# A change to a kernel

A Trainium2 kernel in raw Bass. Each change is traced through the code before it is run; then its result is given, and at the end why.

## The inputs

From the reference program:

~~~python
kernel_name = 'mk_flamingo_gated_d4_seqx_r8_c74a87'
~~~

The reference program's inputs, by name, type and shape:

~~~text
x: float32 [16, 128, 256]
ctx_2048: float32 [16, 128, 256]
mask_BxS2_bk0: bool [16, 128]
g_xattn: float32 [4]
g_ffn: float32 [4]
L0_xattn_decay: float32 []
L0_xattn_W_in: float32 [256, 256]
L0_xattn_b_in: float32 [256]
L0_xattn_W_out: float32 [256, 256]
L0_xattn_b_out: float32 [256]
L0_xattn_gamma: float32 [256]
L0_xattn_beta: float32 [256]
L0_ffn_weight: float32 [256, 256]
L0_ffn_scale_weight: float32 [256]
L0_ffn_bias: float32 [256]
L1_ffn_router_w: float32 [16, 256]
L1_ffn_w_gate: float32 [16, 256, 176]
L1_ffn_w_up: float32 [16, 256, 176]
L1_ffn_w_down: float32 [16, 176, 256]
L1_ffn_sh_gate: float32 [256, 704]
L1_ffn_sh_up: float32 [256, 704]
L1_ffn_sh_down: float32 [704, 256]
L1_ffn_sh_gate_w: float32 [256, 1]
L2_xattn_Wq: float32 [256, 256]
L2_xattn_Wk: float32 [256, 256]
L2_xattn_Wv: float32 [256, 256]
L2_ffn_wa: float32 [256, 16]
L2_ffn_rg: float32 [16, 256, 128]
L2_ffn_rgb: float32 [16, 128]
L2_ffn_rw1: float32 [16, 256, 128]
L2_ffn_rb1: float32 [16, 128]
L2_ffn_rw2: float32 [16, 128, 256]
L2_ffn_rb2: float32 [16, 256]
L2_ffn_sg: float32 [2, 256, 128]
L2_ffn_sgb: float32 [2, 128]
L2_ffn_sw1: float32 [2, 256, 128]
L2_ffn_sb1: float32 [2, 128]
L2_ffn_sw2: float32 [2, 128, 256]
L2_ffn_sb2: float32 [2, 256]
L3_xattn_gamma: float32 []
L3_ffn_gate_weight: float32 [16, 256]
L3_ffn_expert_bias: float32 [16]
L3_ffn_gate_proj: float32 [16, 128, 256]
L3_ffn_up_proj: float32 [16, 128, 256]
L3_ffn_down_proj: float32 [16, 256, 128]
L3_ffn_shared_gate: float32 [128, 256]
L3_ffn_shared_up: float32 [128, 256]
L3_ffn_shared_down: float32 [256, 128]
~~~

## The kernel

This version passes the check below. Parts that the changes do not touch are left out, as marked.

~~~python
import itertools
from contextlib import ExitStack
import concourse.bass as bass
from concourse import mybir
F32 = mybir.dt.float32
BF16 = mybir.dt.bfloat16
I32 = mybir.dt.int32
U8 = mybir.dt.uint8
ALU = mybir.AluOpType
ACT = mybir.ActivationFunctionType
AX = mybir.AxisListType
ds = bass.ds
P = 128
NB = 16
# ... lines 15 to 21 stand in the diff
FILL = -3.0e38
BARRED = -2.9e38
TAKEN = -3.2e38
LN_EPS = 1e-5
ROUTED = -(-((4 * NB * P + NE * (P - 1)) // P) // 8) * 8
PACKED = (("g_xattn", 4), ("g_ffn", 4), ("decay", 1), ("l0_bin", C), ("l0_gamma", D), ("l0_beta", D),
          ("l0_bout", D), ("l0_win", C * D), ("l0_wout", C * D), ("l0_scale", D), ("l0_bias", D), ("l0_w", C * D),
          ("l1_router", C * 17), ("l2_router", C * 16), ("l3_router", C * 16), ("l3_gamma", 1), ("l3_ebias", 16),
          ("l2_sb", 2 * C), ("l2_wq", C * D), ("l2_wk", C * D), ("l2_wv", C * D))
CHUNKED = ("l0_win", "l0_wout", "l0_w", "l1_router", "l2_router", "l3_router", "l2_wq", "l2_wk", "l2_wv")
class Chain:
    def __init__(self, eng, sem, base=0):
        self.eng, self.sem, self.base, self.n = eng, sem, base, 0
    def __call__(self, ins):
        ins.then_inc(self.sem, 1)
        self.n += 1
        self.eng.wait_ge(self.sem, self.base + self.n)
        return ins
def flat(ap):
    return ap.rearrange("p a b -> p (a b)")
class At:
    def __init__(self, k, j=None, steps=NB // 2 - 1):
        self.k, self.j, self.steps = k, j, steps
        self.u = k % 2
    def count(self, each, plus=0):
        if self.j is None:
            return self.k * each + plus
        return self.j * (2 * each) + (self.k * each + plus)
    def of(self, view):
        view = view[:]
        if self.j is None:
            return view[:, self.k:self.k + 1]
        lo = self.k - self.k % 2
        dims = "abcd"[:len(view.shape) - 2]
        pairs = view[:, lo:lo + 2 * self.steps].rearrange(f"p (j u) {' '.join(dims)} -> p j u {' '.join(dims)}", u=2)
        return pairs[:, ds(self.j, 1), self.k % 2]
def each_of_four(eng, body):
    with eng.Fori(0, NB // 4) as j:
        for u in range(4):
            def part(view, u=u):
                names = "abcd"[:len(view.shape) - 2]
                dims = " ".join(names)
                return view[:].rearrange(f"p (j u) {dims} -> p j u {dims}", u=4)[:, ds(j, 1), u]
            body(part)
def each_batch(eng, body):
    body(None, At(0), At(1))
    with eng.Fori(0, NB // 2 - 1) as j:
        body(At(0, j), At(1, j), At(2, j))
        body(At(1, j), At(2, j), At(3, j))
    body(At(NB - 2), At(NB - 1), None)
def each_batch_far(eng, body):
    steps = NB // 2 - 2
    body(None, At(0), At(1), At(2))
    with eng.Fori(0, steps) as j:
        body(*(At(k, j, steps) for k in range(4)))
        body(*(At(k, j, steps) for k in range(1, 5)))
    body(*(At(k) for k in range(NB - 4, NB)))
    body(At(NB - 3), At(NB - 2), At(NB - 1), None)
    body(At(NB - 2), At(NB - 1), None, None)
def build(nc, io):
    with ExitStack() as top:
        _build(nc, io, top)
def _build(nc, io, top):
    def sb(name, shape, dt=F32, at=None):
        return (at or top).enter_context(nc.sbuf_tensor(name, shape, dt))
    WEIGHTS = 20 * C * 2 * 176 + 16 * 2 * D + 6 * D
    bank = [top.enter_context(nc.psum_tensor(f"bank{i}", [P, 512], F32)) for i in range(8)]
    x = sb("x", [P, NB, D])
    xn_wide = sb("xn_wide", [P, NB, W])
    xn = xn_wide[:, :, 0:D]
    ctx = sb("ctx", [P, NB, D])
    ctxT = sb("ctxT", [P, NB, C, P])
    weights = sb("weights", [P, WEIGHTS])
    ident = sb("ident", [P, P])
    ones = sb("ones", [P, P])
    neg_half = sb("neg_half", [P, 64])
    stats = sb("stats", [P, NB, 6])
    var = sb("var", [P, 2, NB])
    nmean = sb("nmean", [P, NB])
    offset = sb("offset", [P, NB])
# ... lines 102 to 106 left out
    xs_wide = sb("xs_wide", [P, 2, W])
# ... lines 108 to 140 left out
    def write_zeros(eng, first, end):
        of_block = slots_in.rearrange("(t p) d -> p t d", p=P)
        for e in range(first, end):
            eng.dma_start(of_block[:, e * NB:(e + 1) * NB, :], xs_wide[:, 0:1, :].broadcast_to([P, NB, W])
# ... lines 145 to 186 left out
        nc.vector.tensor_tensor(var[:, 0, :], stats[:, :, 1], stats[:, :, 4], ALU.subtract).then_inc(own, 1)
        nc.vector.tensor_tensor(var[:, 1, :], stats[:, :, 2], stats[:, :, 5], ALU.add).then_inc(own, 1)
        dve.wait_ge(own, 3)
        nc.vector.tensor_tensor(var[:, 0, :], var[:, 0, :], var[:, 0, :], ALU.mult).then_inc(own, 1)
        nc.vector.tensor_scalar(var[:, 1, :], var[:, 1, :], 1.0 / D, LN_EPS, ALU.mult, ALU.add).then_inc(own, 1)
        nc.vector.tensor_scalar(nmean[:], nmean[:], -0.5, None, ALU.mult).then_inc(own, 1)
        dve.wait_ge(own, 6)
        nc.vector.scalar_tensor_tensor(var[:, 1, :], var[:, 0, :], 0.25, var[:, 1, :], ALU.mult,
                                       ALU.add).then_inc(var_ready, 1)
        dve.wait_ge(rstd_ready, 1)
    def finish_pool(pool, var_ready, rstd_ready):
        pool.wait_ge(var_ready, 1)
        nc.gpsimd.tensor_tensor(rstd[:], var[:, 1, :], neg_half[:, 0:NB], ALU.pow).then_inc(rstd_ready, 1)
    def norm_tile(out, src, t):
        return nc.vector.tensor_scalar(out, t.of(src).rearrange("p a d -> p (a d)"),
                                       t.of(nmean[:]), t.of(rstd[:]), ALU.add, ALU.mult)
    def setup_and_decay(measure, root, stats_ready, rooted, zeroed):
        with ExitStack() as st:
            sem = lambda n: nc.alloc_semaphore(f"l0a_{n}")
            x_in = [sem(f"x_in{i}") for i in range(4)]
            ctx_in = [sem(f"ctx_in{i}") for i in range(4)]
            (cleared, gates_ready, own, cw_ready, based, beta_added, sums_done, sumT_ready, in_done, inT_ready,
             s_done, s_copied, spread, summed, g_ready, x_ready, w_ready) = (
                sem(n) for n in ("cleared", "gates", "own", "cw", "based", "beta", "sums", "sumT", "in", "inT",
                                 "s", "sc", "spread", "summed", "g", "x", "w"))
            numbers_i = sb("numbers_i", [P, ROUTED], I32, st)
            lanes_i = sb("lanes_i", [P, 4], I32, st)
            base_i = sb("base_i", [P, NE], I32, st)
            token_i = sb("token_i", [P, NB, 4], I32, st)
            spare_i = sb("spare_i", [P, 8], I32, st)
            K = sb("K", [P, 1], F32, st)
            powers, kbc = (row_space[:, 3 * D + i * P:3 * D + i * P + P] for i in range(2))
            cw = sb("cw", [P, 2], F32, st)
            centre = sb("centre", [P, C + 1], F32, st)
            bb = sb("bb", [P, C], F32, st)
            sumT = sb("sumT", [P, C, NB], F32, st)
            inT = sb("inT", [P, C, NB], F32, st)
            gg = row_space[:, 0:2 * D].rearrange("p (i d) -> p i d", i=2)
            summary = row_space[0:NB, 2 * D:3 * D]
            first = sum(n for _, n in PACKED[:[k for k, _ in PACKED].index("l0_scale")])
            quarter = lambda i: slice(4 * i, 4 * i + 4)
            w = small["l0_w"]
            block = st.enter_context(nc.Block())
            @block.sync
            def _(sp):
                for i in range(4):
                    sp.dma_start(x[:, quarter(i)], io["x"][:, quarter(i)]).then_inc(x_in[i], 16)
                for i in range(4):
                    sp.dma_start(ctx[:, quarter(i)], io["ctx"][:, quarter(i)]).then_inc(ctx_in[i], 16)
                sp.dma_start(ctxT[:], io["ctxT"]).then_inc(ctxT_loaded, 16)
                load_experts(sp, 1)
            @block.scalar
            def _(act):
                act.dma_start(pack[:, 0:first], io["pack"][:, 0:first]).then_inc(pack_loaded, 16)
                act.dma_start(pack[:, first:], io["pack"][:, first:]).then_inc(late_loaded, 16)
                act.dma_start(small["mask"][:], io["mask"]).then_inc(rest_loaded, 16)
                act.dma_start(small["l2_b2"][:], io["l2_b2"]).then_inc(rest_loaded, 16)
                act.wait_ge(pack_loaded, 16)
                nc.scalar.activation(K[:], small["decay"], ACT.Exp, scale=-1.0).then_inc(gates_ready, 1)
                nc.scalar.activation(tg_x[:], small["g_xattn"], ACT.Tanh).then_inc(gates_ready, 1)
                nc.scalar.activation(tg_f[:], small["g_ffn"], ACT.Tanh).then_inc(gates_ready, 1)
                act.wait_ge(late_loaded, 16)
                act.wait_ge(gates_ready, 3)
                nc.scalar.mul(small["l0_bias"], small["l0_bias"], tg_f[:, 0:1])
                nc.scalar.mul(small["l0_scale"], small["l0_scale"], tg_f[:, 0:1]).then_inc(w_ready, 1)
                act.wait_ge(s_done, 1)
                nc.scalar.copy(summary, bank[1][0:NB, D:2 * D]).then_inc(s_copied, 1)
            @block.gpsimd
            def _(pool):
                nc.gpsimd.memset(ident[:], 0.0).then_inc(cleared, 1)
                nc.gpsimd.memset(ones[:], 1.0).then_inc(cleared, 1)
                nc.gpsimd.memset(neg_half[:], -0.5).then_inc(cleared, 1)
                pool.iota(numbers_i[:], pattern=[[1, ROUTED]], base=0, channel_multiplier=0).then_inc(cleared, 1)
                pool.iota(lanes_i[:], pattern=[[0, 4]], base=1, channel_multiplier=1).then_inc(cleared, 1)
                pool.iota(base_i[:], pattern=[[NB * P, NE]], base=1, channel_multiplier=0).then_inc(cleared, 1)
                pool.iota(token_i[:], pattern=[[4 * P, NB], [1, 4]], base=-int(FAR), channel_multiplier=4
                          ).then_inc(cleared, 1)
                pool.iota(spare_i[:], pattern=[[P, 8]], base=4 * NB * P - int(FAR), channel_multiplier=1
                          ).then_inc(cleared, 1)
                pool.wait_ge(cleared, 8)
                nc.gpsimd.affine_select(out=ident[:], in_=ident[:], compare_op=ALU.not_equal, fill=1.0, base=0,
                                        pattern=[[-1, P]], channel_multiplier=1).then_inc(cleared, 1)
                nc.gpsimd.memset(xs_wide[:], 0.0)
                nc.gpsimd.tensor_copy(numbers[:], numbers_i[:])
                for i in range(4):
                    nc.gpsimd.tensor_scalar(lanes[:, i:i + 1], lanes_i[:, i:i + 1], TAG * i, None, ALU.add)
                nc.gpsimd.tensor_copy(expert_base[:], base_i[:])
                nc.gpsimd.tensor_copy(token_rows[:], token_i[:])
                nc.gpsimd.tensor_copy(spare_rows[:], spare_i[:])
                root(pool, 0)
                root(pool, 1)
                pool.wait_ge(own, 9)
                for b in range(NB):
                    pool.wait_ge(based, b + 1)
                    nc.gpsimd.tensor_tensor(x[:, b, :], x[:, b, :], gg[:, 1, :], ALU.add).then_inc(beta_added, 1)
                pool.wait_ge(w_ready, 1)
                for c in range(C):
                    nc.gpsimd.tensor_tensor(w[:, c, :], w[:, c, :], small["l0_scale"], ALU.mult)
                for b in range(NB):
                    pool.wait_ge(stats_ready, NB + b + 1)
                    nc.gpsimd.tensor_tensor(xn[:, b, :], xn[:, b, :], gg[:, 0, :], ALU.mult).then_inc(g_ready, 1)
                    if b == 8:
                        root(pool, 2)
                for i in (3, 4, 5):
                    root(pool, i)
            @block.vector
            def _(dve):
                def moments_of_x(b):
                    if b % 4 == 0:
                        dve.wait_ge(x_in[b // 4], 16)
                    nc.vector.bn_stats(stats[:, b, :], x[:, b, :]).then_inc(stats_ready, 1)
                for b in range(8):
                    moments_of_x(b)
                measure(dve, 0)
                step = Chain(dve, own)
                dve.wait_ge(gates_ready, 1)
                step(nc.vector.tensor_scalar(K[:], K[:], 1.0, None, ALU.add))
                step(nc.vector.reciprocal(K[:], K[:]))
                dve.wait_ge(cleared, 9)
                step(nc.vector.tensor_scalar(kbc[:], ones[:], K[:], None, ALU.mult))
                step(nc.vector.tensor_tensor_scan(powers[:], kbc[:], ident[:], 0.0, ALU.mult, ALU.add))
                step(nc.vector.tensor_reduce(cw[:, 0:1], powers[:], AX.X, ALU.add))
                step(nc.vector.tensor_scalar(cw[:, 0:1], cw[:, 0:1], 1.0 / P, None, ALU.mult))
                dve.sem_inc(cw_ready, 1)
                for b in range(8, NB):
                    moments_of_x(b)
                measure(dve, 1)
                dve.wait_ge(gates_ready, 3)
                step(nc.vector.tensor_scalar(gg[:, 0, :], small["l0_gamma"], tg_x[:, 0:1], None, ALU.mult))
                step(nc.vector.tensor_scalar(gg[:, 1, :], small["l0_beta"], tg_x[:, 0:1], None, ALU.mult))
                for b in range(NB):
                    if b % 8 == 0:
                        dve.wait_ge(rooted, 2 * (b // 8) + 2)
                    if b == 8:
                        step(nc.vector.memset(bb[:], 0.0))
                    nc.vector.tensor_scalar(xn[:, b, :], x[:, b, :], nmean[:, b:b + 1], rstd[:, b:b + 1], ALU.add,
                                            ALU.mult).then_inc(based, 1)
                wout, bout = small["l0_wout"], small["l0_bout"]
                step(nc.vector.tensor_reduce(centre[:, 0:C], wout, AX.X, ALU.add))
                step(nc.vector.tensor_reduce(centre[:, C:C + 1], bout, AX.X, ALU.add))
                step(nc.vector.tensor_scalar(centre[:], centre[:], -1.0 / D, None, ALU.mult))
                for c in range(C):
                    step(nc.vector.tensor_scalar(wout[:, c, :], wout[:, c, :], centre[:, c:c + 1], None, ALU.add))
                step(nc.vector.tensor_scalar(bout, bout, centre[:, C:C + 1], None, ALU.add))
                dve.wait_ge(sums_done, 1)
                nc.vector.tensor_copy(sumT[:], bank[0][:, 0:32].rearrange("p (b c) -> p c b", c=C)).then_inc(sumT_ready, 1)
                step(nc.vector.tensor_copy(cw[:, 1:2], bank[0][:, 32:33]))
                step(nc.vector.tensor_scalar(bb[:], small["l0_bin"], cw[:, 1:2], None, ALU.mult))
                dve.wait_ge(in_done, 1)
                for c in range(C):
                    nc.vector.tensor_scalar(inT[:, c, :], bank[1][:, c * NB:(c + 1) * NB], bb[:, c:c + 1], None,
                                            ALU.add).then_inc(inT_ready, 1)
                dve.wait_ge(based, NB)
                def moments_of_sum(b):
                    dve.wait_ge(summed, b + 1)
                    nc.vector.bn_stats(stats[:, b, :], xn[:, b, :]).then_inc(stats_ready, 1)
                    if b % 8 == 7:
                        measure(dve, 2 + b // 8)
                def moments_after(b):
                    dve.wait_ge(x_ready, b + 1)
                    nc.vector.bn_stats(stats[:, b, :], x[:, b, :]).then_inc(stats_ready, 1)
                    if b % 8 == 7:
                        measure(dve, 4 + b // 8)
                for b in range(NB):
                    dve.wait_ge(spread, b + 1)
                    nc.vector.tensor_tensor(xn[:, b, :], xn[:, b, :], bank[2 + b % 6][:, 0:D], ALU.add).then_inc(summed, 1)
# ... lines 353 to 619 left out
    def many_heads(tiles, scattered):
        H, HD, G, W, N = 32, 8, 4, 32, 8
        carve = carver()
        with ExitStack() as st:
# ... lines 624 to 643 left out
            v = [carve([P, C, G * 4, W]) for _ in range(2)]
# ... lines 645 to 677 left out
            def _(pool):
# ... lines 679 to 698 left out
                def scatter(t, i):
                    if (t, i) == (0, 0):
                        pool.wait_ge(placed, 2)
                    pool.indirect_dma_start(out=slots_in, in_=xn_wide[:, t, :], in_offset=None,
# ... lines 703 to 734 left out
            def _(pe):
# ... lines 736 to 758 left out
                def values(b, c):
# ... lines 760 to 764 left out
                    for g in range(G):
                        for j in range(4):
                            last = nc.tensor.matmul(PV[W * j:W * j + W, g * P:(g + 1) * P],
                                                    v[b % 2][:, c, 4 * g + j, :], e[:, G * c + g, j, :],
                                                    start=(c == 0 and g == 0), stop=(c == C - 1),
                                                    skip_group_check=True, tile_position=(0, W * j))
# ... lines 771 to 813 left out
                        nc.tensor.matmul(T[:, D + NE:D + NE + n_counts], rt["before"], flat(chosen), start=True,
                                         stop=True)
# ... lines 816 to 1029 left out
    def channel_heads(rt, scattered):
        H, HD, L = 8, 16, D
        G, N, AHEAD, SB, TB = 4, 8, 14, 3, 3
        carve = carver()
        with ExitStack() as st:
# ... lines 1035 to 1078 left out
            def _(pool):
# ... lines 1080 to 1101 left out
                nc.gpsimd.tensor_copy(xn_wide[:, :, D + 4:D + 8], token_rows[:]).then_inc(marked, 1)
# ... lines 1103 to 1126 left out
                def scatter(t, i):
                    if i == 0 and t in (0, FIRST):
                        pool.wait_ge(placed, 2 if t == 0 else 4)
                    pool.indirect_dma_start(out=slots_in, in_=xn_wide[:, t, :], in_offset=None,
# ... lines 1131 to 1169 left out
                    nc.tensor.matmul(T[:, L + NE:L + NE + n], rt["before"][:], flat(chosen), start=True, stop=True)
# ... lines 1171 to 1510 left out
    def place_tokens(layer, dve, step, rt, t0, t1, counted, PRE, CNT, placed):
# ... lines 1512 to 1535 left out
        nc.vector.tensor_scalar(xn_wide[:, sl, D:D + 4], best[:, sl, 0:4], TAG * layer, None, ALU.add).then_inc(placed, 1)
# ... lines 1537 to 1591 left out
    def mixture(layer, rt, carve, t0, scattered, late=0):
# ... lines 1593 to 1597 left out
        U = 4 if layer == 1 else 8
        turns = total // U - 1
# ... lines 1600 to 1602 left out
        with ExitStack() as st:
# ... lines 1604 to 1606 left out
            loaded = [sem(f"loaded{i}") for i in range(U)]
            stored = [sem(f"stored{i}") for i in range(U)]
# ... lines 1609 to 1618 left out
            xg2 = routed_space([P, U - 2, W])
            y = routed_space([P, U, D])
# ... lines 1621 to 1625 left out
            xg = [xs_wide[:, 0:1], xs_wide[:, 1:2]] + [xg2[:, i:i + 1] for i in range(U - 2)]
# ... lines 1627 to 1647 left out
            class Tile:
# ... lines 1649 to 1654 left out
                def count(self, plus=1):
                    return self.c + plus if self.j is None else self.j * U + (self.c + plus)
                def count_dma(self, plus=1):
                    turn = (self.c // U + plus) * 16
                    return turn if self.j is None else self.j * 16 + turn
                def of(self, view):
                    if self.j is None:
                        return view[:, self.c:self.c + 1]
                    lo = self.c - self.c % U
                    names = " ".join("abcd"[:len(view.shape) - 2])
                    v = view[:, lo:lo + U * turns].rearrange(f"p (j u) {names} -> p j u {names}", u=U)
                    return v[:, ds(self.j, 1), self.c % U]
            def each_step(eng, step):
                for c in range(U):
                    step(Tile(c))
                with eng.Fori(0, turns) as j:
                    for c in range(U, 2 * U):
# ... lines 1672 to 1675 left out
            def _(pool):
                if layer < 3:
                    make_before(pool, rt, tri_ready)
                if layer == 1:
                    nc.gpsimd.tensor_copy(xn_wide[:, :, D + 4:D + 8], token_rows[:]).then_inc(marked, 1)
# ... lines 1681 to 1683 left out
                for t in range(t0 - late // k, NB):
                    if t in [g[0] for g in groups]:
                        pool.wait_ge(placed, 2 * [g[0] for g in groups].index(t) + 2)
                    for i in range(k):
                        pool.indirect_dma_start(out=slots_in, in_=xn_wide[:, t, :], in_offset=None,
                                                out_offset=bass.IndirectOffsetOnAxis(ap=row_in[:, t, i:i + 1], axis=0)
                                                ).then_inc(scattered, 16)
                for n in range(total):
                    pool.wait_ge(y_copied, n + 3)
                    pool.wait_ge(places, n + 1)
                    pool.indirect_dma_start(out=slots_out, in_=y[:, n % U, :], in_offset=None,
                                            out_offset=bass.IndirectOffsetOnAxis(ap=y_rows[:, n % U:n % U + 1], axis=0)
                                            ).then_inc(stored[n % U], 16)
            @block.sync
            def _(sp):
# ... lines 1699 to 1702 left out
                def load(n):
                    sp.reg_load(held, n.of(tile_block))
                    at = sp.snap(held, min_val=0, max_val=NE * NB - 1)
                    if n.j is not None:
                        sp.wait_ge(turned, n.count(1 - U))
                        sp.wait_ge(picked, n.count(1 - U))
                    sp.dma_start(xg[n.c % U], blocks[:, ds(at, 1)]).then_inc(loaded[n.c % U], 16)
                sp.wait_ge(tiles_listed, 1)
                sp.wait_ge(scattered, 16 * NB * k)
                for c in range(U):
                    load(Tile(c))
                with sp.Fori(0, turns) as j:
                    for c in range(U, 2 * U):
                        load(Tile(c, j))
            @block.tensor
            def _(pe):
# ... lines 1719 to 1797 left out
                    nc.tensor.matmul(PRE[g].rearrange("p t e -> p (t e)"), rt["before"][:], flat(chosen), start=True,
                                     stop=True)
# ... lines 1800 to 1823 left out
                def turn_x(n):
                    pe.wait_ge(loaded[n.c % U], n.count_dma())
                    for c in range(C):
                        last = nc.tensor.transpose(XT[n.c % 2][:, c * P:(c + 1) * P],
                                                   xg[n.c % U][:, 0, c * P:(c + 1) * P], ident[:])
# ... lines 1829 to 1925 left out
            def _(dve):
# ... lines 1927 to 1954 left out
                        of, n = slice(*groups[g]), groups[g][1] - groups[g][0]
                        dve.wait_ge(act_done, 2 * g + 2)
                        step(nc.vector.tensor_scalar(row[:, 1, of], row[:, 1, of], 1.0, None, ALU.add))
                        step(nc.vector.reciprocal(row[:, 1, of], row[:, 1, of]))
                        step(nc.vector.tensor_scalar(comb[:, of, NE], row[:, 1, of], tg_f[:, 1:2], None, ALU.mult))
                        yield
                        step(nc.vector.tensor_reduce(row[:, 0, of], prob[:, of, 0:NE], AX.X, ALU.add))
                        step(nc.vector.reciprocal(row[:, 0, of], row[:, 0, of]))
                        step(nc.vector.tensor_tensor(prob[:, of, 0:NE], prob[:, of, 0:NE],
                                                     row[:, 0, of].unsqueeze(2).broadcast_to([P, n, NE]), ALU.mult))
                        yield
                        return
                    step(nc.vector.memset(comb[:, :, NE:20], 1.0))
                    step(nc.vector.tensor_scalar(comb[:, :, NE:20], comb[:, :, NE:20], tg_f[:, layer:layer + 1], None,
                                                 ALU.mult))
                    yield
                    if layer == 2:
                        yield from sigmoid_scores(step, rt, t0, NB)
                    else:
                        yield from bias_scores(step, rt, t0, NB)
                        yield from best_groups(step, rt, t0, NB)
                def choosing(g):
                    yield from scores(g)
                    yield from choose(layer, dve, step, rt, *groups[g], sel_ready)
                def placing(g):
                    yield from place_tokens(layer, dve, step, rt, *groups[g], (counted, g + 1), PRE[g], CNT[g], placed)
                    yield from share_out(layer, step, rt, *groups[g])
                    if g == len(groups) - 1:
                        yield from list_tiles(layer, dve, step, rt)
                        yield from weigh_rows(layer, dve, step, rt)
                        dve.sem_inc(tiles_listed, 1)
                choice, placement = ([part(g) for g in range(len(groups))] for part in (choosing, placing))
                def shared_hidden(n):
                    p, i = chunks[n]
                    wide = D if i < whole else P
                    dve.wait_ge(sh_gated, n + 1)
                    up = s_GU[n % 3][:, wide:2 * wide]
                    part = sh_h4[:, n % ring, 0:wide]
                    if layer == 2:
                        nc.vector.scalar_tensor_tensor(part, up, small["l2_sb"][:, C + i:C + i + 1], part, ALU.add,
                                                       ALU.mult).then_inc(sh_h, 1)
                    else:
                        nc.vector.tensor_tensor(part, part, up, ALU.mult).then_inc(sh_h, 1)
                def shared_add(t):
                    if layer == 2:
                        nc.vector.scalar_tensor_tensor(x[:, t, :], xn[:, t, :], tg_f[:, 2:3], x[:, t, :], ALU.mult,
                                                       ALU.add).then_inc(sh_based, 1)
                        dve.wait_ge(sh_based, t + 1)
                    dve.wait_ge(sh_used, pieces * (t // 2 + 1))
                    nc.vector.scalar_tensor_tensor(x[:, t, :], s_Y[t % 2][:, 0:D], comb[:, t, NE:NE + 1], x[:, t, :],
                                                   ALU.mult, ALU.add).then_inc(sh_added, 1)
                for n in range(len(chunks) + 3):
                    if n >= 3 and chunks[n - 3][1] == pieces - 1:
                        for u in range(2):
                            shared_add(2 * chunks[n - 3][0] + u)
                    if not fronted and 1 <= n <= NB - ahead:
                        take_logits(ahead + n - 1)
                    if n < len(chunks):
                        shared_hidden(n)
                    if not fronted and n == NB - ahead:
                        below_largest(1)
                    g = sum(n >= start for start in starts) - 1
                    for _ in range(pace):
                        next(choice[g] if n < count_at[g] else placement[g], None)
                    if n + 1 == count_at[g]:
                        for _ in choice[g]:
                            pass
                    if n + 1 in starts:
                        for _ in placement[g]:
                            pass
                for _ in placement[-1]:
                    pass
                def hidden(n):
                    dve.wait_ge(sg_ready, n.count())
                    nc.vector.tensor_tensor(h[:, n.c % 2, :], h[:, n.c % 2, :], GU[n.c % 2][:, I:2 * I],
                                            ALU.mult).then_inc(h_ready, 1)
                def copy_y(n):
                    dve.wait_ge(y_ready, n.count())
                    if n.j is not None or n.c >= U:
                        dve.wait_ge(stored[n.c % U], n.count_dma(0))
                    nc.vector.tensor_copy(y[:, n.c % U, :], Y[n.c % 2][:, 0:D]).then_inc(y_copied, 1)
                def pick(n):
                    dve.wait_ge(loaded[n.c % U], n.count_dma())
                    marks = xg[n.c % U][:, 0, D:W]
                    nc.vector.scalar_tensor_tensor(found[:, n.c % 2, :], marks[:, 0:4], n.of(own_slot), marks[:, 4:8],
                                                   ALU.is_equal, ALU.mult).then_inc(picked, 1)
                def add_up(n):
                    dve.wait_ge(picked, n.count())
                    nc.vector.tensor_reduce(place[:, n.c % 4:n.c % 4 + 1], found[:, n.c % 2, :], AX.X,
                                            ALU.add).then_inc(totalled, 1)
                def put(n):
                    u = n.c % U
                    dve.wait_ge(totalled, n.count())
                    nc.vector.tensor_scalar(y_rows[:, u:u + 1], place[:, n.c % 4:n.c % 4 + 1], spare_rows[:, u:u + 1],
                                            FAR, ALU.min, ALU.add).then_inc(places, 1)
                def tile_step(n):
                    for part, n in ((hidden, n - 1), (pick, n - 1), (copy_y, n - 3), (add_up, n - 1), (put, n - 3)):
                        if n.there():
                            part(n)
                each_step(dve, tile_step)
                for i in range(U):
                    dve.wait_ge(stored[i], total // U * 16)
    def combine(layer):
        n = shape_of(layer)[0]
        sets = 4 if layer == 2 else NB
        with ExitStack() as st:
            sem = lambda n: nc.alloc_semaphore(f"c{layer}_{n}")
            block = st.enter_context(nc.Block())
            carve = carver(layer)
            space = xn_wide[:].rearrange("p t d -> p (t d)")
            if layer == 3:
                space = weights[:]
            rows = [space[:, i * 4 * D:i * 4 * D + n * D].rearrange("p (i d) -> p i d", d=D) for i in range(sets)]
            of_token = slots_out[0:NB * P * 4].rearrange("(t p i) d -> p t i d", p=P, i=4)
            if layer == 2:
                E = MOE[layer]["E"]
                cT = carve([E, 2, P])
                c_turned, cT_ready, b_ready, b_added = (sem(n) for n in ("ct", "cT", "b", "ba"))
                CT, BIAS = bank[4:6], bank[6:8]
                @block.tensor
                def _(pe):
                    def turn(t):
                        nc.tensor.transpose(CT[t % 2][0:E, 0:P], comb[:, t, 0:E], ident[:]).then_inc(c_turned, 1)
                    turn(0)
                    for t in range(NB):
                        if t + 1 < NB:
                            turn(t + 1)
                        pe.wait_ge(cT_ready, t + 1)
                        if t >= 2:
                            pe.wait_ge(b_added, t - 1)
                        nc.tensor.matmul(BIAS[t % 2][:, 0:D], cT[:, t % 2, :], small["l2_b2"][:], start=True,
                                         stop=True).then_inc(b_ready, 1)
                @block.scalar
                def _(act):
                    for t in range(NB):
                        act.wait_ge(c_turned, t + 1)
                        nc.scalar.copy(cT[:, t % 2, :], CT[t % 2][0:E, 0:P]).then_inc(cT_ready, 1)
            ready = [sem(f"ready{i}") for i in range(sets)]
            added = sem("added")
            place = lambda t, i: t // 2 * 2 * n + 2 * i + t % 2 + 1
            @block.sync
            def _(sp):
                for t in range(NB):
                    if t >= sets:
                        sp.wait_ge(added, place(t - sets, n - 1))
                    sp.dma_start(rows[t % sets], of_token[:, t, 0:n, :]).then_inc(ready[t % sets], 16)
            if layer == 3:
                @block.scalar
                def _(act):
                    for t in range(0, NB, 2):
                        act.wait_ge(added, place(t + 1, n - 1))
                        act.dma_start(io["out"][:, t:t + 2, :], x[:, t:t + 2, :]).then_inc(out_stored, 16)
                    act.wait_ge(out_stored, 16 * NB // 2)
            @block.vector
            def _(dve):
                for pair in range(0, NB, 2):
                    for t in (pair, pair + 1) if layer == 2 else ():
                        dve.wait_ge(b_ready, t + 1)
                        nc.vector.tensor_tensor(x[:, t, :], x[:, t, :], BIAS[t % 2][:, 0:D], ALU.add).then_inc(b_added, 1)
                    if layer == 2:
                        dve.wait_ge(b_added, pair + 2)
                    for i in range(n):
                        for t in (pair, pair + 1):
                            if i:
                                dve.wait_ge(added, place(t, i - 1))
                            else:
                                dve.wait_ge(ready[t % sets], 16 * (t // sets + 1))
# ... lines 2122 to 2173 left out
def kernel(**inputs):
# ... lines 2175 to 2232 left out
    io["slots_in"] = nc.dram_tensor("slots_in", [NE * NB * P, W], F32, kind="Internal").ap()
# ... lines 2234 to 2238 left out
~~~

## The check

Each version is built for the chip and then run in the instruction-level simulator with its race detector on. The run must end, and the outputs must be finite and agree with the reference within bounds. A version can fail by a data race, a semaphore race, a deadlock, NaN or inf, wrong values, a read of memory that it has not written, or a refusal by the build. The simulator fills memory that was never written with NaN and refuses most reads of bytes that still belong to an earlier tile.

## Change 1, to the kernel above

~~~diff
--- before.py
+++ after.py
@@ -15,7 +15,7 @@
 D = 256
 C = D // P
 NE = 16
-W = D + 8
+W = D + 16
 TAG = 65536.0
 FAR = 65536.0
 PAD = 24
~~~

### Trace

1. The diff has one hunk. `W = D + 8` becomes `W = D + 16`, so W goes from 264 to 272. It resizes `xn_wide` [P, NB, W], `xs_wide` [P, 2, W], `xg2` [P, U-2, W] and the DRAM tensor `slots_in` [NE*NB*P, W]. It also moves the end of `marks = xg[...][:, 0, D:W]`, the zero broadcast in `write_zeros`, and the row moved by every `indirect_dma_start(... in_=xn_wide[:, t, :])`. No semaphore and no PSUM bank is named.

2. Does the W inside `many_heads` pick up the new value? It has its own `H, HD, G, W, N = 32, 8, 4, 32, 8`, so `v` and the `PV[W * j:W * j + W, ...]` tiles stay at 32. Its `scatter` takes `xn_wide[:, t, :]`, which follows the outer shape of 272 whatever the local name says.

3. Space. `xn_wide` grows by 16*8*4 = 512 bytes per partition and `xs_wide` by 2*8*4 = 64. `xg2` grows by 6*8*4 = 192 at U = 8, or by 64 at U = 4, inside `routed_space`, whose carving lines are left out. The growth is small and the total cannot be formed. No refusal follows from the printed lines.

4. Shapes. `write_zeros` broadcasts `xs_wide[:, 0:1, :]` to [P, NB, W] onto 16 blocks of `slots_in`, and both sides are 272 wide. The list `xg` mixes `xs_wide[:, 0:1]` with slices of `xg2`, again both 272. `marks` becomes 16 wide, yet `pick` uses `marks[:, 0:4]` and `marks[:, 4:8]`, the same absolute columns as before: 256..259 and 260..263. `turn_x` transposes c*P to (c+1)*P, so columns 0..255 only. Shapes agree everywhere printed.

5. `combine` flattens `xn_wide` as `space`. For layer 2, with sets = 4, it uses up to 4*4*256 = 4096 floats. The tensor now has 16*272 = 4352, so the slices fit.

6. Who writes each column of `xn_wide[:, t, :]` before the first scatter? Columns 0..255 come through `xn = xn_wide[:, :, 0:D]`, for example `nc.vector.tensor_scalar(xn[:, b, :], ...)`. Columns 256..259 come from `place_tokens`: `xn_wide[:, sl, D:D + 4]`. Columns 260..263 come from `nc.gpsimd.tensor_copy(xn_wide[:, :, D + 4:D + 8], token_rows[:])`, printed in `mixture` for layer 1 and again in `channel_heads`. At W = 264 these three cover the row exactly.

7. Now the row runs to column 271. Who writes 264..271? The memset in `setup_and_decay` is `nc.gpsimd.memset(xs_wide[:], 0.0)`, a different tensor. No printed line clears `xn_wide`. The layer 2 `combine` loads its rows across the flat space, but the layer 1 scatter precedes any such load, since layer 1 writes the token rows that layer 2 then scatters without rewriting. So for t = 0, i = 0 of the layer 1 mixture, 8 floats per partition, 32 bytes, have no writer.

8. Does the DMA really read them? `in_=xn_wide[:, t, :]` names the full 272 columns, and the destination row of `slots_in` is 272 wide. The source therefore includes 264..271 on every partition, for t = 0, for t = 8 and for t = 15 alike. No wait, the one on `placed` included, can supply the missing bytes.

9. Could those bytes merely travel and do no harm? The zeroing of `slots_in` does not help, because the scatter overwrites the zeros in used rows with the unwritten contents. `load` then brings them into `xg`. By step 4 neither `pick` nor `turn_x` computes on columns 264..271, so NaN would not reach an output through arithmetic. The fault is met earlier, at the scatter itself: a read of SBUF that the kernel never wrote, which the check counts as a failure.

10. Ordering: `scattered`, `loaded[...]`, `stored[...]` and `picked` count the same number of DMAs and instructions as before. A wider row changes no increment, and no race or cycle is introduced.

11. Weighing: the unwritten tail of `xn_wide` read by the first layer 1 `indirect_dma_start` is certain on every schedule and comes first. NaN as the reported symptom is second, and a pass remains possible only if a plain move of unwritten bytes is tolerated. The forecast is a failure by a read of never-written memory.

Verdict before the run: it reads memory that it has not written, or goes out of bounds (chance of passing: 20 in 100).

### Result

The version read memory that it had not written, or went out of bounds.

~~~text
RuntimeError: Attempt to read data for sbuf tensor xn_wide (id: 7) accessed memory that's partially uninitialized
~~~

## Trying a fix

Steps 7 to 9 found this: the message names `xn_wide`, partially uninitialized, and its columns 264 to 271 have no writer. A repair can write `D + 8:W` of all NB tiles before the first scatter; beside the `xs_wide` memset, once covers every scatter.

~~~diff
--- before.py
+++ after.py
@@ -268,4 +268,5 @@
                                         pattern=[[-1, P]], channel_multiplier=1).then_inc(cleared, 1)
                 nc.gpsimd.memset(xs_wide[:], 0.0)
+                nc.gpsimd.memset(xn_wide[:, :, D + 8:W], 0.0)
                 nc.gpsimd.tensor_copy(numbers[:], numbers_i[:])
                 for i in range(4):
~~~

The memset gives all 16 rows a finite tail, and later DMA loads in `combine` can only replace it with written data. It changes no semaphore count and no space total. Its bytes are disjoint from `xn`, and it relies on the block's end for ordering, likely as the neighbouring `xs_wide` memset does. The remaining risk is a left-out line that assumes 264 columns or a row tail of 8. A pass is likely. Chance of passing: 85 in 100.

The patched version passed the check.

The run confirms that the memset supplies the missing contents and fits the printed schedule; the patched version was not run on a chip. It removes the unwritten read, keeps the change and gives up no printed overlap. By the printed lines nothing computes on these columns, so on a chip the memset would change no output, and the patch only quiets the check. The try's "have no writer" is sure only before the layer 2 `combine`. If `n` is 4 there, which rests on the left-out `shape_of`, its loads reach flat index 4095 and so cover the tails of tiles 0 to 14. Ordering by the block's end was a guess at left-out lines.

## Why change 1 failed

The rule comes from the check: a DMA read that touches unwritten SBUF bytes is refused, whether or not anything computes on them. Before the change, `W = D + 8` made the three writers of step 6 fill the row exactly, so a DMA of the whole row met only written bytes.

In the printed code a chip would only carry stray bytes: `pick` uses `marks[:, 0:4]` and `marks[:, 4:8]`, and `turn_x` stays below column 256. By those lines only the checker objects; a chip was not run.

The trace in hindsight. The forecast was right. Steps 6 and 7 decided it: 256 + 4 + 4 = 264 columns written against 272 read. The growth figures recount correctly: 16\*8\*4 = 512, 2\*8\*4 = 64, 6\*8\*4 = 192, and 4\*4\*256 = 4096 against 16\*272 = 4352.

Step 7's "layer 2 then scatters without rewriting" and its scatter at t = 0, i = 0 of the layer 1 mixture rest on left-out lines; the printed loop starts at `t0 - late // k`. The result settles step 11's doubt: this read of unwritten bytes is itself refused. It does not name the instruction, so the first scatter is only the likely reader. The patched version passes with the same W, so the space doubt of step 3 closes too.

To carry over. When a row-width constant grows, list the writers of every column of each tensor that is moved as a whole row; padding that no computation uses must still be written before a DMA reads it under this checker.
